# A change to a kernel

A Trainium2 kernel in raw Bass. Each change is traced through the code before it is run; then its result is given, and at the end why.

## The inputs

From the reference program:

~~~python
kernel_name = 'mk_decoder_preln_d4_seqx_r8_040d6f'
~~~

The reference program's inputs, by name, type and shape:

~~~text
x: float32 [8, 128, 128]
ctx_1024: float32 [8, 128, 128]
mask_BxS2_bf1: bool [8, 128]
L0_attn_ln_w: float32 [128]
L0_attn_ln_b: float32 [128]
L0_attn_W_in: float32 [128, 512]
L0_attn_conv_w: float32 [256, 1, 4]
L0_attn_conv_b: float32 [256]
L0_attn_W_xproj: float32 [256, 136]
L0_attn_W_dt: float32 [8, 256]
L0_attn_b_dt: float32 [256]
L0_attn_A_log: float32 [256, 64]
L0_attn_D: float32 [256]
L0_attn_W_out: float32 [256, 128]
L0_xattn_W_q: float32 [128, 128]
L0_xattn_W_kv: float32 [128, 256]
L0_xattn_W_c: float32 [128, 128]
L0_ffn_gate_weight: float32 [8, 128]
L0_ffn_w_gate: float32 [8, 64, 128]
L0_ffn_w_up: float32 [8, 64, 128]
L0_ffn_w_down: float32 [8, 128, 64]
L0_ffn_ws_gate: float32 [128, 128]
L0_ffn_ws_up: float32 [128, 128]
L0_ffn_ws_down: float32 [128, 128]
L1_attn_qkv_w: float32 [384, 128]
L1_attn_qkv_b: float32 [384]
L1_attn_proj_w: float32 [128, 128]
L1_attn_proj_b: float32 [128]
L1_attn_rel_pos_emb: float32 [255, 128]
L1_xattn_W: float32 [128, 256]
L1_xattn_b: float32 [128]
L1_ffn_Wg: float32 [128, 16]
L1_ffn_bg: float32 [16]
L1_ffn_bias: float32 [16]
L1_ffn_W1: float32 [16, 128, 256]
L1_ffn_b1: float32 [16, 256]
L1_ffn_W2: float32 [16, 256, 128]
L1_ffn_b2: float32 [16, 128]
L2_attn_wq: float32 [128, 128]
L2_attn_wk: float32 [128, 32]
L2_attn_wv: float32 [128, 32]
L2_attn_wo: float32 [128, 128]
L2_xattn_w_sim: float32 [384]
L2_xattn_b_sim: float32 [1]
L2_xattn_W_qv: float32 [512, 128]
L2_xattn_b_qv: float32 [128]
L2_ffn_ln1_w: float32 [128]
L2_ffn_ln1_b: float32 [128]
L2_ffn_ln2_w: float32 [128]
L2_ffn_ln2_b: float32 [128]
L2_ffn_Wqkv: float32 [128, 384]
L2_ffn_bqkv: float32 [384]
L2_ffn_Wo: float32 [128, 128]
L2_ffn_bo: float32 [128]
L2_ffn_gate_W: float32 [128, 8]
L2_ffn_fc1_w: float32 [8, 512, 128]
L2_ffn_fc1_b: float32 [8, 512]
L2_ffn_fc2_w: float32 [8, 128, 512]
L2_ffn_fc2_b: float32 [8, 128]
L3_attn_W_attn: float32 [128, 256]
L3_attn_b_attn: float32 [256]
L3_attn_W_k2: float32 [128, 128]
L3_attn_b_k2: float32 [128]
L3_attn_W_proj: float32 [128, 128]
L3_attn_b_proj: float32 [128]
L3_xattn_Wq: float32 [128, 128]
L3_xattn_bq: float32 [128]
L3_xattn_Wk: float32 [128, 128]
L3_xattn_bk: float32 [128]
L3_xattn_Wv: float32 [128, 128]
L3_xattn_bv: float32 [128]
L3_xattn_Wo: float32 [128, 128]
L3_xattn_bo: float32 [128]
L3_ffn_shared_up: float32 [512, 128]
L3_ffn_shared_gate: float32 [512, 128]
L3_ffn_shared_down: float32 [128, 512]
L3_ffn_routed_up: float32 [7, 512, 128]
L3_ffn_routed_gate: float32 [7, 512, 128]
L3_ffn_routed_down: float32 [7, 128, 512]
L3_ffn_router_w: float32 [7, 128]
~~~

## The kernel

This version passes the check below. Parts that the changes do not touch are left out, as marked.

~~~python
from contextlib import ExitStack
import numpy as np
import concourse.bass as bass
from concourse import mybir
F32 = mybir.dt.float32
BF16 = mybir.dt.bfloat16
U8 = mybir.dt.uint8
U32 = mybir.dt.uint32
I32 = mybir.dt.int32
ACT = mybir.ActivationFunctionType
ALU = mybir.AluOpType
AX = mybir.AxisListType
B, S, D = 8, 128, 128
T = B * S
HALF = 512
H, DH = 16, 8
HG = 4
NG = H // HG
EPS = 1e-5
NEG = -1.0e30
BIG = float(2 ** 30)
INNER, STATE, RANK, TAPS = 256, 64, 8, 4
IC = INNER // 128
FREQ = S // 2 + 1
PAIRS, QUADS = 64, 16
ROW = D + 2
BLOCKS = {"L1f": 31, "L2f": 23, "L3f": 22}
class Steps:
    def __init__(self, sem):
        self.sem, self.n, self.i, self.k = sem, 0, None, 0
    def inc(self, instruction):
        instruction.then_inc(self.sem, 1)
        if self.i is None:
            self.n += 1
            return self.n
        self.k += 1
        return self.i * self.per + (self.n + self.k)
    def done(self, engine, instruction):
        engine.wait_ge(self.sem, self.inc(instruction))
# ... lines 40 to 45 left out
class Tally:
    def __init__(self, sem):
        self.sem, self.n, self.base = sem, 0, 0
# ... lines 49 to 53 left out
class Ring:
    def __init__(self, sem, depth, spare=0):
        self.sem, self.depth, self.spare = sem, depth, spare
        self.start = depth + spare
    def ended(self, n):
        return n + (self.start + 1)
    def free(self, n):
        return n + (self.spare + 1)
def layout(name_shapes):
    table, at = {}, 0
    for name, n in name_shapes:
        table[name] = (at, n)
# ... lines 66 to 84 left out
         ("dft", S), ("dft_swapped", S), ("corr_same", S), ("corr_swapped", S), ("roll_same", S), ("roll_swapped", S),
         ("L3f_router", 7)]
ROWS = [("L1a_bv", D), ("L1a_bo", D), ("L1x_b", D), ("L1f_bg", 16), ("L1f_bias", 16), ("L2x_b", D), ("L2x_bsim", 1),
        ("L2f_bv", D), ("L2f_bo", D), ("L3a_bo", D),
        ("L3x_bq", D), ("L3x_bk", D), ("L3x_bv", D), ("L3x_bo", D)]
# ... lines 90 to 95 stand in the diff
        self.n_norm = self.n_attn = self.n_tail = self.n_moe = self.n_route = 0
        def sb(name, shape, dt=F32):
            return ctx.enter_context(nc.sbuf_tensor(name, shape, dt))
        def sem(name):
            return ctx.enter_context(nc.semaphore(name))
        self.X = sb("X", [S, B, D])
        self.XN = sb("XN", [S, B, D])
# ... lines 103 to 105 left out
        self.O = sb("O", [S, B, D])
        self.mamba_pack = sb("mamba_pack", [128, MAMBA_N])
        self.small_pack = sb("small_pack", [128, SMALL_N])
        self.row_pack = sb("row_pack", [128, ROWS_N])
        self.neghalf, self.scratch = sb("neghalf", [S, B]), sb("scratch", [S, 1])
        self.identb = sb("identb", [128, 128], BF16)
        self.causalb, self.strictb = sb("causalb", [S, S], BF16), sb("strictb", [S, S], BF16)
        self.flipb = sb("flipb", [S, S], BF16)
        self.causal = lambda g, b: [(self.identb[:], bcast_mid(self.causalb[:], HG))]
        self.strict = lambda g, b: [(self.identb[:], bcast_mid(self.strictb[:], HG))]
        self.onesb, self.not_earlierb = sb("onesb", [S, S], BF16), sb("not_earlierb", [S, S], BF16)
        self.run_on = sb("run_on", [128, 17 * 16])
        self.slots_set = sem("slots_set")
        self.rel = sb("rel", [128, 2, D])
        self.pos_bias = sb("pos_bias", [S, H, S])
        self.mask8 = sb("mask8", [128, T], U8)
        self.masked_cos, self.masked_sin = sb("masked_cos", [D, B, S]), sb("masked_sin", [D, B, S])
        self.q_mask, self.k_mask = sb("q_mask", [128, T], BF16), sb("k_mask", [128, T], BF16)
        self.bias_loaded = sem("bias_loaded")
        self.ctx_mean = sb("ctx_mean", [D, B])
        self.loaded_x, self.loaded_mamba, self.loaded_rest = sem("loaded_x"), sem("loaded_mamba"), sem("loaded_rest")
        self.loaded_small = sem("loaded_small")
        self.stored = sem("stored")
        self.pe_steps, self.act_steps = Steps(sem("pe_steps")), Steps(sem("act_steps"))
        self.dve_steps, self.pool_steps = Steps(sem("dve_steps")), Steps(sem("pool_steps"))
        self.stats_ready, self.rstd_ready = sem("stats_ready"), sem("rstd_ready")
        self.normed, self.turned = sem("normed"), sem("turned")
# ... lines 133 to 136 left out
        self.proj, self.evac = sem("proj"), sem("evac")
        self.n_proj = self.n_evac = self.n_values = 0
# ... lines 139 to 150 left out
        self.sb, self.sem = sb, sem
# ... lines 152 to 159 left out
    def w(self, name, rows=slice(0, 128)):
        for table, pack in ((MAMBA_AT, self.mamba_pack), (SMALL_AT, self.small_pack)):
            if name in table:
                at, n = table[name]
                return pack[rows, at:at + n]
        raise KeyError(name)
    def row(self, name):
        at, n = ROWS_AT[name]
        return self.row_pack[:, at:at + n]
def bcast_mid(ap, n):
    return ap.unsqueeze(1).to_broadcast([ap.shape[0], n, ap.shape[1]])
# ... lines 171 to 173 left out
    for _ in range(times):
        nc.tensor.matmul(out, m.identb[:], bcast_mid(m.identb[:], HG), start=True, stop=True)
def start_stage(nc, m):
    d = m.dram
    with nc.Block() as block:
        @block.sync
        def _(sp):
            sp.dma_start(m.X[:], d["x"]).then_inc(m.loaded_x, 16)
            sp.dma_start(m.mamba_pack[:], d["mamba"]).then_inc(m.loaded_mamba, 16)
            sp.dma_start(m.row_pack[:], d["rows"].to_broadcast([128, ROWS_N])).then_inc(m.loaded_rest, 16)
            sp.dma_start(m.CT[:], d["ctx_feat"]).then_inc(m.loaded_rest, 16)
            sp.dma_start(m.CTOK[:], d["ctx_tok"]).then_inc(m.loaded_rest, 16)
            sp.dma_start(m.rel[:], d["rel_pos"]).then_inc(m.loaded_rest, 16)
            sp.dma_start(m.mask8[:], d["mask"].to_broadcast([128, T])).then_inc(m.loaded_rest, 16)
        @block.gpsimd
        def _(pool):
            nc.gpsimd.memset(m.neghalf[:], -0.5)
        @block.tensor
        def _(pe):
            for ring in m.rings["tensor"]:
                pe.sem_inc(ring.sem, ring.start)
        @block.scalar
        def _(act):
            for ring in m.rings["scalar"]:
                act.sem_inc(ring.sem, ring.start)
        @block.vector
        def _(dve):
# ... lines 201 to 203 left out
            m.dve_steps.done(dve, nc.vector.memset(m.k_mask[:], 0.0))
            nc.vector.memset(m.q_mask[32:33, :], 1.0)
            nc.vector.memset(m.k_mask[32:33, :], BIG)
            dve.wait_ge(m.loaded_x, 16)
            dve.wait_ge(m.loaded_mamba, 16)
            nc.vector.tensor_copy(m.identb[:], m.w("ident"))
def norm_stage(nc, m, src, dst, weight=None, bias=None):
    with ExitStack() as ctx:
# ... lines 212 to 218 stand in the diff
        self.stats = ctx.enter_context(nc.sbuf_tensor(f"stats{n}", [S, B, 6], F32))
# ... lines 220 to 226 stand in the diff
        HB = B // 2
        def copy_turned(engine, half):
            out, in_ = m.XNT[:, half * HALF:(half + 1) * HALF], ps[:, half * HALF:(half + 1) * HALF]
            if engine is nc.vector:
                if weight is None:
# ... lines 232 to 239 left out
        def _(dve):
            for half in range(2):
# ... lines 242 to 246 left out
                dve.wait_ge(m.dve_steps.sem, v)
                for b in batches:
                    v = m.dve_steps.inc(nc.vector.bn_aggr(mv[:, b, :], stats[:, b, :]))
                dve.wait_ge(m.dve_steps.sem, v)
                bs = slice(half * HB, (half + 1) * HB)
                nc.vector.tensor_scalar(ve[:, bs], mv[:, bs, 1], EPS, None, ALU.add).then_inc(m.stats_ready, 1)
# ... lines 253 to 257 left out
            dve.wait_ge(m.turned, 2 * n + 1)
            copy_turned(nc.vector, 0)
        @block.gpsimd
        def _(pool):
            for half in range(2):
                bs = slice(half * HB, (half + 1) * HB)
                pool.wait_ge(m.stats_ready, 2 * n + half + 1)
                nc.gpsimd.tensor_tensor(rstd[:, bs], ve[:, bs], m.neghalf[:, bs], ALU.pow).then_inc(m.rstd_ready, 1)
# ... lines 266 to 271 left out
                t = nc.tensor.transpose(ps[:, b * S:(b + 1) * S], dst[:, b, :], m.w("ident"))
# ... lines 273 to 277 left out
        def _(act):
            act.wait_ge(m.turned, 2 * n + 2)
            copy_turned(nc.scalar, 1)
def project(nc, m, jobs):
    with ExitStack() as ctx:
        ps = [ctx.enter_context(nc.psum_tensor(f"proj_ps{m.n_proj}_{i}", [128, HALF], F32)) for i in range(4)]
        block = ctx.enter_context(nc.Block())
# ... lines 285 to 290 left out
        def _(pe):
            for u, (j, half) in enumerate(units):
                weights, sources = jobs[j][1:3]
                if u >= 4:
                    pe.wait_ge(m.evac, base_e + u - 3)
                for i, (w, s) in enumerate(zip(weights, sources)):
                    t = nc.tensor.matmul(ps[u % 4][0:w.shape[1], :], w, s[:, cols(half)], start=(i == 0),
                                         stop=(i == len(weights) - 1))
                t.then_inc(m.proj, 1)
        @block.scalar
        def _(act):
            for u, (j, half) in enumerate(units):
                out, weights, sources, bias, func = (*jobs[j], None)[:5]
# ... lines 304 to 313 left out
def attention_inputs(nc, m, parts, v_source=None, v_weight=None, v_bias=None, turn=None, fresh=False):
    call = m.n_proj
    slots = 2 if turn else 4
    units = [(j, half) for j in range(len(parts)) for half in range(2)]
    with ExitStack() as ctx:
        ps = [[ctx.enter_context(nc.psum_tensor(f"in_ps{call}_{i}_{k}", [128, HALF], F32))
               for k in range(2 if turn else 1)] for i in range(slots)]
# ... lines 321 to 324 left out
        block = ctx.enter_context(nc.Block())
# ... lines 326 to 349 left out
        def copy_values(half, with_bias):
            bs = slice(4 * half, 4 * half + 4)
            out, in_ = m.V[:, bs, :, 0:DH], heads(pv[:, bs, :])
            if with_bias:
                bias = v_bias.rearrange("p (h d) -> p h d", h=H).unsqueeze(1).to_broadcast([S, B // 2, H, DH])
# ... lines 355 to 373 left out
        def _(pool):
            if fresh:
                nc.gpsimd.memset(m.V[:, :, :, DH:DH + 1], 1.0)
                nc.gpsimd.memset(m.V[:, :, :, DH + 1:], 0.0)
            if turn:
                for u, (j, half) in enumerate(units):
                    pool.wait_ge(m.evac, base_e + u + 1)
                    out = parts[j][0][:, cols(half)].rearrange("p (b s) -> p b s", b=B // 2)
                    nc.gpsimd.tensor_tensor(out, out, swapped[u][:], ALU.add)
        @block.scalar
        def _(act):
            if not turn:
                for u, (j, half) in enumerate(units):
                    out, bias = parts[j][0][:, cols(half)], parts[j][3]
# ... lines 388 to 393 left out
def attend(nc, m, QT, KT, O, bias, beside=None):
# ... lines 395 to 397 left out
    UNITS = B * NG
    with ExitStack() as ctx:
        sb = lambda name, shape, dt=F32: ctx.enter_context(nc.sbuf_tensor(f"{name}_a{call}", shape, dt))
        ps = lambda name, shape: ctx.enter_context(nc.psum_tensor(f"{name}{call}", shape, F32))
# ... lines 402 to 409 left out
        block = ctx.enter_context(nc.Block())
        ident = m.w("ident")
        @block.gpsimd
        def _(pool):
            for b in range(B):
                if beside is not None and b >= 2:
                    beside(pool, b - 2)
                if b >= 2:
                    pool.wait_ge(m.scored, U0 + (b - 1) * NG)
                nc.gpsimd.tensor_tensor(KH[b % 2][:], bcast_mid(KT[:, b * S:(b + 1) * S], HG),
                                        bcast_last(m.w("head_mask"), S), ALU.mult).then_inc(m.kh_ready, 1)
# ... lines 421 to 512 left out
        def _(act):
            def exp(u):
# ... lines 515 to 517 left out
                for j in range(HG):
                    t = nc.scalar.activation(shifted[u % 4][:, j, :], scores[u % 4][:, j, :], ACT.Exp, scale=-1.0,
                                             bias=nmax[:, u % 4, j:j + 1])
                t.then_inc(m.exped, 1)
            def evacuate(b):
# ... lines 523 to 525 left out
                nc.scalar.activation(POs[b % 2][:], PO[:], ACT.Copy).then_inc(m.po_copied, 1)
# ... lines 527 to 533 left out
def out_project(nc, m, O, weight, bias_row=None, bias_times=1.0, target=None, norm=None):
    Y = m.X if target is None else target
    n = m.n_tail
    m.n_tail += 1
    with ExitStack() as ctx:
        OT = ctx.enter_context(nc.sbuf_tensor(f"OT{n}", [D, T], F32))
        ps = ctx.enter_context(nc.psum_tensor(f"tail_t{n}", [D, T], F32))
        py = ctx.enter_context(nc.psum_tensor(f"tail_y{n}", [S, B, D], F32))
        norm = Norm(nc, m, ctx, *(norm or (m.X, m.XN)))
        block = ctx.enter_context(nc.Block())
# ... lines 544 to 548 left out
        def _(pe):
            for b in range(B):
                t = nc.tensor.transpose(ps[:, b * S:(b + 1) * S], O[:, b, :], m.w("ident"))
                if b % 4 == 3:
                    t.then_inc(m.proj, 1)
            for b in range(B):
# ... lines 555 to 557 left out
                if b % 4 == 3:
                    t.then_inc(m.proj, 1)
        @block.scalar
        def _(act):
            for half in range(2):
                act.wait_ge(m.proj, base_p + half + 1)
                nc.scalar.activation(OT[:, halves[half]], ps[:, halves[half]], ACT.Copy).then_inc(m.evac, 1)
        @block.vector
        def _(dve):
            if bias_row is not None:
                m.dve_steps.done(dve, nc.vector.scalar_tensor_tensor(
                    out=Y[:], in0=bcast_mid(bias_row, B), scalar=bias_times, in1=Y[:], op0=ALU.mult, op1=ALU.add))
        def add(dve, half):
            dve.wait_ge(m.proj, base_p + 3 + half)
            bs = slice(4 * half, 4 * half + 4)
# ... lines 573 to 634 stand in the diff
        norm = Norm(nc, m, ctx, m.X, m.XN)
        block = ctx.enter_context(nc.Block())
        base = m.n_proj
        m.n_proj += 2
        @block.tensor
        def _(pe):
            for b in range(B):
                for k, (source, w) in enumerate(terms):
                    t = nc.tensor.matmul(py[:, b, :], source(b), w, start=(k == 0), stop=(k == len(terms) - 1))
                if b % 4 == 3:
                    t.then_inc(m.proj, 1)
        @block.vector
        def _(dve):
            if bias_row is not None:
                m.dve_steps.done(dve, nc.vector.tensor_tensor(m.X[:], m.X[:], bcast_mid(bias_row, B), ALU.add))
        def add(dve, half):
            dve.wait_ge(m.proj, base + half + 1)
            bs = slice(4 * half, 4 * half + 4)
            return m.dve_steps.sem, m.dve_steps.inc(
                nc.vector.tensor_tensor(m.X[:, bs, :], m.X[:, bs, :], py[:, bs, :], ALU.add))
        norm.emit(block, add)
def mamba_stage(nc, m):
    norm_stage(nc, m, m.X, m.XN)
    norm_stage(nc, m, m.XN, m.O, m.w("ln_w"), m.w("ln_b"))
    with ExitStack() as outer:
        sb = lambda name, shape, dt=F32: outer.enter_context(nc.sbuf_tensor(name, shape, dt))
        u, gate, delta, du = (sb(name, [128, IC, T]) for name in ("u", "gate", "delta", "du"))
        A = sb("A", [128, IC, STATE])
        A_pairs = sb("A_pairs", [128, IC, QUADS, 2, STATE])
        D_order = sb("D_order", [128, IC, 128])
        B2, C2 = sb("B2", [128, T]), sb("C2", [128, T])
# ... lines 666 to 673 stand in the diff
        ps = lambda name, rows=128: ctx.enter_context(nc.psum_tensor(name, [rows, HALF], F32))
        padded = [sb(f"padded{c}", [128, B, S + TAPS - 1]) for c in range(IC)]
        conv = sb("conv", [128, IC, T])
        dt_low = sb("dt_low", [RANK, T])
        low, e, w, ln_w = (m.small_pack[:, k * IC * T:(k + 1) * IC * T].rearrange("p (c t) -> p c t", c=IC)
# ... lines 679 to 692 left out
        HB = B // 2
        halves = range(2)
        block = ctx.enter_context(nc.Block())
        @block.sync
        def _(sp):
            for h in halves:
                sp.wait_ge(du_ready, h + 1)
                for c in range(IC):
                    rows = m.dram["du_rows"][h * HB:(h + 1) * HB, c, :, :].rearrange("b r t -> r b t")
                    sp.dma_start(rows, du[:, c, cols[h]].rearrange("r (b t) -> r b t", b=HB)).then_inc(du_stored[h], 16)
        @block.tensor
        def _(pe):
            for ps, at, done, copied in ((Xp, 0, x_done, x_copied), (Gp, INNER, g_done, g_copied)):
                for h in halves:
                    for c in range(IC):
                        if h:
                            pe.wait_ge(copied, c + 1)
                        weight = W_in[:, at + c * 128:at + (c + 1) * 128]
                        nc.tensor.matmul(ps[c][:], weight, m.XNT[:, cols[h]], start=True, stop=True).then_inc(done, 1)
# ... lines 712 to 730 left out
        def _(act):
# ... lines 732 to 745 left out
            for h in halves:
# ... lines 747 to 754 left out
                for c in range(IC):
                    act.wait_ge(delta_done, h * IC + c + 1)
                    nc.scalar.activation(delta[:, c, cols[h]], Dp[c][:], ACT.Identity,
                                         bias=m.w("b_dt")[:, c:c + 1]).then_inc(delta_copied, 1)
# ... lines 759 to 765 left out
        def _(dve):
# ... lines 767 to 805 left out
            for h in halves:
# ... lines 807 to 810 left out
                nc.vector.tensor_tensor(at(du, h), at(delta, h), at(u, h), ALU.mult).then_inc(du_ready, 1)
        @block.gpsimd
        def _(pool):
            for c in range(IC):
                nc.gpsimd.memset(padded[c][:, :, 0:TAPS - 1], 0.0).then_inc(pads_ready, 1)
            nc.gpsimd.tensor_tensor(m.X[:], m.X[:], m.XN[:], ALU.add)
            nc.gpsimd.memset(Cz[:], 0.0)
            pool.wait_ge(a_ready, 1)
            for c in range(IC):
# ... lines 820 to 859 stand in the diff
    with ExitStack() as ctx:
        sb = lambda name, shape, dt=F32: ctx.enter_context(nc.sbuf_tensor(name, shape, dt))
        h = [m.small_pack[:, 0:S * PAIRS], sb("h1", [128, S * PAIRS])[:]]
        at_token = [a.rearrange("p (x t) -> p x t", t=S) for a in h]
        flat = lambda a: a.rearrange("p b d -> p (b d)")
        ring = [flat(m.XN[:]), m.XNT[:], flat(m.O[:]), flat(m.masked_cos[:]), flat(m.masked_sin[:]),
                flat(m.pos_bias[:, 0:H // 2, :]), flat(m.pos_bias[:, H // 2:, :])]
        R = len(ring)
        ring = [a.rearrange("p (s i t) -> p s i t", s=2, i=4) for a in ring]
# ... lines 869 to 880 stand in the diff
            rows = m.dram["du_rows"]
            for k in range(TILES):
                b, c, side, q = place(k)
                if k % (TILES // 2) == 0:
                    sp.wait_ge(du_stored[k // (TILES // 2)], 16 * IC)
                if k >= R:
                    sp.wait_ge(scanned, k - R + 1)
                first = ((b * IC + c) * 128 + 64 * side + 8 * q) * S
                for j in range(2):
# ... lines 890 to 897 stand in the diff
                b = place(k)[0]
# ... lines 899 to 904 stand in the diff
                if p >= 2:
                    pe.wait_ge(scanned, 2 * p - DEEP + 2)
                else:
                    pe.wait_ge(zeroed, DEEP)
                    if p == 1:
                        pe.wait_ge(scanned, 1)
# ... lines 911 to 921 left out
            def gather(n, part):
                b = n // IC
                if part == 0:
                    pe.wait_ge(scanned, (n + 1) * PER)
# ... lines 926 to 934 left out
                if part == 2:
                    t.then_inc(summed, 1)
            def fill(n, slot):
                if slot and n:
                    pe.wait_ge(y_copied, n)
                out = YT[:, 2:4, :] if slot else Y[:, 2:4, :, :]
                for _ in range(2 if slot else 8):
                    nc.tensor.matmul(out, m.identb[:], m.q_mask[:, 0:2 * S], start=True, stop=True)
            def turn_back(n):
                b, c = n // IC, n % IC
                pe.wait_ge(sum_copied, n + 1)
                if n >= 2:
                    pe.wait_ge(y_copied, n - 1)
                for j in range(2):
                    rows = slice(64 * j, 64 * j + 64)
                    for half in range(2):
                        at = slice(64 * half, 64 * half + 64)
                        nc.tensor.matmul(YT[rows, n % 2, at], D_order[:, c, rows],
                                         u[:, c, b * S + 64 * half:b * S + 64 * half + 64], start=True, stop=False)
# ... lines 954 to 968 stand in the diff
                if b:
                    act.wait_ge(summed, IC * b)
                for j in range(2):
                    rows = slice(64 * j, 64 * j + 64)
                    first = Cz[rows, 0, j:j + 1]
                    window = bass.AP(first.tensor, first.offset, [first.ap[0], [16 * 32, 8], [34, 16]])
                    t = nc.scalar.activation(window, C2[rows, b * S:(b + 1) * S].rearrange("p (i m) -> p i m", i=8),
                                             ACT.Copy)
                t.then_inc(c_placed, 1)
            def copy_sum(n):
                act.wait_ge(summed, n + 1)
                nc.scalar.activation(Ys[n % 2][:], Y[:, n % 2, :, :], ACT.Copy).then_inc(sum_copied, 1)
            def copy_y(n):
                b, c = n // IC, n % IC
                if n == 0:
                    for stored in du_stored:
                        act.wait_ge(stored, 16 * IC)
                act.wait_ge(sum_turned, n + 1)
                nc.scalar.activation(du[:, c, b * S:(b + 1) * S], YT[:, n % 2, :], ACT.Copy).then_inc(y_copied, 1)
            place_c(0)
            for k in range(TILES + 11):
                if k < TILES:
                    act.wait_ge(multiplied, k + 1)
                    x = decay[k % DEEP][:, :, :, 1:S].rearrange("p s i t -> p (s i) t")
                    nc.scalar.activation(x, x, ACT.Exp).then_inc(decayed, 1)
                if k >= 15 and k % 8 == 7 and (k - 15) // 8 < UNITS:
                    copy_sum((k - 15) // 8)
                if k % 16 == 7 and 0 < k // 16 < B:
# ... lines 997 to 1006 stand in the diff
                dve.wait_ge(decayed, k + 1)
                dve.wait_ge(fed, k + 1)
                if n >= 2 and k % PER == 0:
                    dve.wait_ge(summed, n - 1)
# ... lines 1011 to 1016 stand in the diff
        self.onehot = onehot
        self.n = n = m.n_route
        m.n_route += 1
        self.EP = EP = 16 if E > 8 else 8
        sb = lambda name, shape, dt=F32: ctx.enter_context(nc.sbuf_tensor(f"{name}_r{n}", shape, dt))
# ... lines 1022 to 1024 left out
        self.ps = ps if ps is not None else ctx.enter_context(nc.psum_tensor(f"logits{n}", [S, B, EP], F32))
    def emit(self, block):
        nc, m, n, E, EP, kind, comb = self.nc, self.m, self.n, self.E, self.EP, self.kind, self.comb
        val, eq, best, index, indexf = self.val, self.eq, self.best, self.index, self.indexf
        wt, tmp, ps = self.wt, self.tmp, self.ps
# ... lines 1030 to 1091 left out
        def _(pe):
            for b in range(B):
                t = nc.tensor.matmul(ps[:, b, 0:E], m.XNT[:, b * S:(b + 1) * S], self.weight, start=True, stop=True)
            t.then_inc(m.logits_done, 1)
# ... lines 1096 to 1107 left out
def sparse_stage(nc, m, layer, routed, FC, kind, func, weights, source, rows=(), b2=None, gated=False, last=False,
                 residual=None, affine=None):
    E, EP = routed, 16 if routed > 8 else 8
# ... lines 1111 to 1114 left out
    F = FC * 128
# ... lines 1116 to 1122 left out
    slots = m.dram[f"slots_{layer}"]
    results = m.dram["results"][0:2 * T + NB * 128, :]
    with ExitStack() as ctx:
        sb = lambda name, shape, dt=F32: ctx.enter_context(nc.sbuf_tensor(f"{name}_s{call}", shape, dt))
        bank = lambda name: ctx.enter_context(nc.psum_tensor(f"{name}_s{call}", [128, HALF], F32))
        sem = lambda name: m.tally(name)
        onehot = sb("onehot", [S, EP, 16], BF16)
        seen, place, count = sb("seen", [S, N]), sb("place", [S, EP, 16]), sb("count", [S, EP, 16])
        blocks, ends, first = sb("blocks", [S, EP]), sb("ends", [S, EP]), sb("first", [S, EP])
# ... lines 1132 to 1134 left out
        W = [space[:, i * WIDTH:(i + 1) * WIDTH] for space in dead for i in range(space.shape[1] // WIDTH)]
        W += [sb(f"W{i}", [128, WIDTH])[:] for i in range(2)]
        DEEP = len(W)
# ... lines 1138 to 1143 left out
        Y = [bank(f"Y{i}") for i in range(2)]
# ... lines 1145 to 1155 left out
        norm = None if last else Norm(nc, m, ctx, m.X, m.XN)
# ... lines 1157 to 1162 left out
        turned, turned_copied, up_done, acted, hid_ready = (
            sem(n) for n in ("turned", "turned_copied", "up_done", "acted", "hid_ready"))
# ... lines 1165 to 1173 left out
        block = ctx.enter_context(nc.Block())
# ... lines 1175 to 1177 left out
            def _(pool):
                nc.gpsimd.tensor_tensor(m.X[:], m.X[:], residual[:], ALU.add).then_inc(residual_added.sem, residual_added.by(1))
# ... lines 1180 to 1296 left out
                    t = nc.tensor.transpose(norm.ps[0:EP, b * S:(b + 1) * S], comb[:, b, :], m.w("ident"))
# ... lines 1298 to 1320 left out
        def _(act):
# ... lines 1322 to 1330 left out
            else:
# ... lines 1332 to 1335 left out
                for j in range(NB):
# ... lines 1337 to 1339 left out
                    for fc in range(FC):
                        t = nc.scalar.activation(hid[j % HIDS][:, fc, :], G[j % UPS][:, fc * 128:(fc + 1) * 128], func,
                                                 bias=W[j % DEEP][:, down + F + fc:down + F + fc + 1])
                    t.then_inc(acted.sem, acted.by(1))
        @block.vector
        def _(dve):
# ... lines 1346 to 1369 left out
            def gate(u, out):
# ... lines 1371 to 1428 left out
            def _(dve):
                for half in range(2):
                    combine(dve, half)
# ... lines 1432 to 1439 left out
        sb = lambda name, shape, dt=F32: ctx.enter_context(nc.sbuf_tensor(f"{name}_f0", shape, dt))
# ... lines 1441 to 1443 left out
        at = lambda c: slice(c * 128, (c + 1) * 128)
# ... lines 1445 to 1479 left out
            def _(act):
                for u, (c, half) in enumerate(units):
                    act.wait_ge(m.proj, base_p + u + 1)
                    nc.scalar.activation(hid[:, c, cols(half)], G[u % 2][:], ACT.Silu)
                    nc.scalar.activation(up[:, c, cols(half)], U[u % 2][:], ACT.Copy).then_inc(m.evac, 1)
            @block.gpsimd
            def _(pool):
                for u, (c, half) in enumerate(units):
                    pool.wait_ge(m.evac, base_e + u + 1)
                    x = hid[:, c, cols(half)]
                    nc.gpsimd.tensor_tensor(x, x, up[:, c, cols(half)], ALU.mult).then_inc(hid_ready, 1)
# ... lines 1491 to 1509 left out
        sb = lambda name, shape, dt=F32: ctx.enter_context(nc.sbuf_tensor(f"{name}_x0", shape, dt))
# ... lines 1511 to 1528 left out
        attend(nc, m, QT, KT, m.O, bias=hidden, beside=split_bias)
    out_project(nc, m, m.O, m.w("L0x_o"))
def attention1(nc, m):
    with ExitStack() as ctx:
        sb = lambda name, shape, dt=F32: ctx.enter_context(nc.sbuf_tensor(f"{name}_a1", shape, dt))
# ... lines 1534 to 1536 left out
        attend(nc, m, QT, KT, m.O,
               bias=lambda g, b: [(m.flipb[:], part[:, g * HG:(g + 1) * HG, :]) for part in m.pos_parts])
# ... lines 1539 to 1548 left out
        sb = lambda name, shape, dt=F32: ctx.enter_context(nc.sbuf_tensor(f"{name}_a2", shape, dt))
# ... lines 1550 to 1553 left out
        attend(nc, m, QT, KT, m.O, bias=m.causal)
    out_project(nc, m, m.O, m.w("L2a_o"))
def bidirectional2(nc, m):
    with ExitStack() as outer:
        sb = lambda name, shape, dt=F32: outer.enter_context(nc.sbuf_tensor(f"{name}_x2", shape, dt))
# ... lines 1559 to 1565 left out
        with ExitStack() as ctx:
            sim = ctx.enter_context(nc.psum_tensor("sim", [S, B, S], F32))
            small = ctx.enter_context(nc.psum_tensor("small_x2", [S, 256], F32))
# ... lines 1569 to 1604 left out
                    nc.tensor.transpose(small[0:B, 128:256], best[:], m.w("ident")).then_inc(m.proj, 2)
                @block.scalar
                def _(act):
                    act.wait_ge(steps.sem, v["shift"])
                    nc.scalar.activation(P[:], P[:], ACT.Exp).then_inc(m.evac, 1)
                    act.wait_ge(steps.sem, v["bshift"])
                    nc.scalar.activation(batt[:], batt[:], ACT.Exp).then_inc(m.evac, 1)
        with ExitStack() as ctx:
            pt = ctx.enter_context(nc.psum_tensor("pt_x2", [S, T], F32))
            hat = ctx.enter_context(nc.psum_tensor("hat", [D, T], F32))
            small = ctx.enter_context(nc.psum_tensor("small2", [S, 256], F32))
# ... lines 1616 to 1621 left out
                    nc.tensor.transpose(small[:, 0:B], batt[:], m.w("ident", slice(0, B))[:, 0:B]).then_inc(m.proj, 1)
                    for b in range(B):
                        t = nc.tensor.transpose(pt[:, b * S:(b + 1) * S], P[:, b, :], m.w("ident"))
# ... lines 1625 to 1661 left out
def block2(nc, m):
    norm_stage(nc, m, m.XN, m.O, m.w("L2n1_w"), m.w("L2n1_b"))
    with ExitStack() as ctx:
        sb = lambda name, shape, dt=F32: ctx.enter_context(nc.sbuf_tensor(f"{name}_b2", shape, dt))
# ... lines 1666 to 1668 left out
        attend(nc, m, QT, KT, m.O, bias=m.causal)
    out_project(nc, m, m.O, m.w("L2f_o"), m.row("L2f_bo"), target=m.XN,
                norm=(m.XN, m.O, m.w("L2n2_w"), m.w("L2n2_b")))
# ... lines 1672 to 1675 left out
        sb = lambda name, shape, dt=F32: ctx.enter_context(nc.sbuf_tensor(f"{name}_a3", shape, dt))
# ... lines 1677 to 1680 left out
        attend(nc, m, QT, KT, m.O, bias=m.causal)
# ... lines 1682 to 1687 left out
                def _(pe):
                    for b in range(B):
                        t = nc.tensor.transpose(later[0:S - 1, b, :], m.XNT[:, b * S + 1:(b + 1) * S], m.w("ident"))
                    t.then_inc(m.proj, 1)
                @block.vector
                def _(dve):
                    dve.wait_ge(m.proj, base + 1)
                    v4 = lambda a: a.rearrange("p b (h d) -> p b h d", h=H)
                    for b in range(B):
                        heads = lambda a: a[0:S - 1, b, :].rearrange("p (h d) -> p h d", h=H)
                        nc.vector.tensor_tensor(m.V[0:S - 1, b, :, 0:DH], heads(later), heads(m.O), ALU.subtract)
        attend(nc, m, QT, K2T, O2, bias=m.strict)
        with nc.Block() as block:
            @block.vector
            def _(dve):
                nc.vector.scalar_tensor_tensor(out=m.O[:], in0=O2[:], scalar=m.w("row1"), in1=m.O[:], op0=ALU.mult,
                                               op1=ALU.add)
# ... lines 1705 to 1709 left out
        sb = lambda name, shape, dt=F32: outer.enter_context(nc.sbuf_tensor(f"{name}_x3", shape, dt))
# ... lines 1711 to 1758 left out
            def _(pe):
                pe.wait_ge(steps.sem, v["sums"])
                nc.tensor.matmul(pc[:], sums[:], m.w("corr_same"), start=True, stop=False)
                nc.tensor.matmul(pc[:], sums_swapped[:], m.w("corr_swapped"), start=False, stop=True).then_inc(m.proj, 1)
                pe.wait_ge(steps.sem, v["wvec"])
                nc.tensor.transpose(pw[:, 0:128], wvec[:], m.w("ident")).then_inc(m.proj, 1)
                pe.wait_ge(steps.sem, v["wT"])
                nc.tensor.matmul(pw[:, 128:256], m.w("dft"), wT[:], start=True, stop=True)
                nc.tensor.matmul(pw[:, 256:384], m.w("dft_swapped"), wT[:], start=True, stop=True).then_inc(m.proj, 1)
            @block.scalar
            def _(act):
                m.load_table(act, ACT.Exp)
                act.wait_ge(steps.sem, v["shift"])
                nc.scalar.activation(wt[:], wt[:], ACT.Exp).then_inc(m.evac, 2)
# ... lines 1773 to 1788 left out
        block = ctx.enter_context(nc.Block())
# ... lines 1790 to 1811 left out
        def _(dve):
            for k in range(3):
                for half in range(2):
                    dve.wait_ge(lin_done, 2 * k + half + 1)
                    bs = slice(4 * half, 4 * half + 4)
                    nc.vector.tensor_tensor(tok[k][:, bs, :], pl[k % 2][:, bs, :],
                                            bcast_mid(m.row("L3x_b" + "qkv"[k]), B // 2), ALU.add).then_inc(tok_ready, 1)
        @block.scalar
        def _(act):
            for u, (k, w, x, half) in enumerate(units):
                act.wait_ge(m.proj, base_p + u + 1)
                nc.scalar.activation(transforms[k][:, cols(half)], pt[u % 4][:], ACT.Copy).then_inc(m.evac, 1)
# ... lines 1824 to 1834 left out
            def _(sp):
                if stages < 3:
                    sp.wait_ge(m.bias_loaded, 16)
                if stages < N_STAGES:
                    for half in range(2):
                        bs = slice(half * (B // 2), (half + 1) * (B // 2))
                        sp.dma_start(dram["out"][:, bs, :], m.X[:, bs, :]).then_inc(m.stored, 16)
                sp.wait_ge(m.stored, 32)
# ... lines 1843 to 1845 left out
def pack(table, total, arrays, rows=128):
    out = np.zeros((rows, total), np.float32)
    for name, (at, n) in table.items():
# ... lines 1849 to 1858 left out
    row, at = 32 * g + 8 * q + 4 * j + r, 64 * j + 32 * (g // 2) + 8 * q + 4 * (g % 2) + r
# ... lines 1860 to 1951 left out
    rel = np.zeros((2 * S, D), np.float32)
# ... lines 1953 to 1961 left out
    gate, up, down = (np.concatenate([i[f"L3_ffn_routed_{n}"], i[f"L3_ffn_shared_{n}"][None]]).transpose(0, 2, 1)
                      for n in ("gate", "up", "down"))
# ... lines 1964 to 1967 left out
def kernel(**inputs):
# ... lines 1969 to 1982 left out
    dram = {name: nc.dram_tensor(name, list(v.shape), mybir.dt.from_np(v.dtype), kind="ExternalInput").ap()
            for name, v in arrays.items()}
    dram["rel_table"] = nc.dram_tensor("rel_table", [H, 2 * S], F32, kind="Internal").ap()
    dram["du_rows"] = nc.dram_tensor("du_rows", [B, IC, 128, S], F32, kind="Internal").ap()
    for layer, blocks in BLOCKS.items():
        dram[f"slots_{layer}"] = nc.dram_tensor(f"slots_{layer}", [blocks * 128, ROW], F32, kind="Internal").ap()
    dram["results"] = nc.dram_tensor("results", [2 * T + max(BLOCKS.values()) * 128, D], F32, kind="Internal").ap()
# ... lines 1990 to 1993 left out
~~~

## The check

Each version is built for the chip and then run in the instruction-level simulator with its race detector on. The run must end, and the outputs must be finite and agree with the reference within bounds. A version can fail by a data race, a semaphore race, a deadlock, NaN or inf, wrong values, a read of memory that it has not written, or a refusal by the build. The simulator fills memory that was never written with NaN and refuses most reads of bytes that still belong to an earlier tile.

## Change 1, to the kernel above

~~~diff
--- before.py
+++ after.py
@@ -90,6 +90,7 @@
 MAMBA_AT, MAMBA_N = layout(MAMBA)
 SMALL_AT, SMALL_N = layout(SMALL)
 ROWS_AT, ROWS_N = layout(ROWS)
+FIRST = SMALL_AT["rope2c"][0]
 class Model:
     def __init__(self, nc, ctx, dram):
         self.nc, self.dram = nc, dram
@@ -212,7 +213,7 @@
         norm = Norm(nc, m, ctx, src, dst, weight, bias)
         norm.emit(ctx.enter_context(nc.Block()))
 class Norm:
-    def __init__(self, nc, m, ctx, src, dst, weight=None, bias=None):
+    def __init__(self, nc, m, ctx, src, dst, weight=None, bias=None, ps=None):
         n = m.n_norm
         m.n_norm += 1
         self.nc, self.m, self.n, self.src, self.dst, self.weight, self.bias = nc, m, n, src, dst, weight, bias
@@ -220,7 +221,7 @@
         self.mv = ctx.enter_context(nc.sbuf_tensor(f"mv{n}", [S, B, 2], F32))
         self.ve = ctx.enter_context(nc.sbuf_tensor(f"ve{n}", [S, B], F32))
         self.rstd = ctx.enter_context(nc.sbuf_tensor(f"rstd{n}", [S, B], F32))
-        self.ps = ctx.enter_context(nc.psum_tensor(f"norm_ps{n}", [D, T], F32))
+        self.ps = ps if ps is not None else ctx.enter_context(nc.psum_tensor(f"norm_ps{n}", [D, T], F32))
     def emit(self, block, complete=None):
         nc, m, n, src, dst, ps = self.nc, self.m, self.n, self.src, self.dst, self.ps
         stats, mv, ve, rstd, weight, bias = self.stats, self.mv, self.ve, self.rstd, self.weight, self.bias
@@ -573,62 +574,6 @@
             return m.dve_steps.sem, m.dve_steps.inc(
                 nc.vector.tensor_tensor(Y[:, bs, :], Y[:, bs, :], py[:, bs, :], ALU.add))
         norm.emit(block, add)
-class EarlyWork:
-    def __init__(self, nc, m, ctx, ps):
-        self.nc, self.m, self.ps = nc, m, ps[0:H, 0:2 * S]
-        self.table = ctx.enter_context(nc.sbuf_tensor("table", [128, 2, H], F32))
-        self.tableT = ctx.enter_context(nc.sbuf_tensor("tableT", [H, 2 * S], F32))
-        self.mask = m.O[:].rearrange("p b d -> p (b d)")
-    def emit(self, block):
-        nc, m, table, tableT, mask, ps = self.nc, self.m, self.table, self.tableT, self.mask, self.ps
-        summed, turned, copied, stored = (m.sem(n) for n in ("table_summed", "table_turned", "table_copied",
-                                                             "table_stored"))
-        widened = m.sem("mask_widened")
-        tab = m.dram["rel_table"]
-        @block.sync
-        def _(sp):
-            sp.wait_ge(copied, 1)
-            sp.dma_start(tab, tableT[:]).then_inc(stored, 16)
-            sp.wait_ge(stored, 16)
-            sp.dma_start(m.pos_bias[:], bass.AP(tab.tensor, tab.offset, [[1, S], [2 * S, H], [1, S]])
-                         ).then_inc(m.bias_loaded, 16)
-            for layer in ("L1f", "L2f", "L3f"):
-                slots = m.dram[f"slots_{layer}"]
-                sp.dma_start(slots, m.dram["slots"][0:slots.shape[0], :]).then_inc(m.slots_set, 16)
-        @block.vector
-        def _(dve):
-            dve.wait_ge(m.loaded_rest, 80)
-            nc.vector.tensor_reduce(table[:], m.rel[:].rearrange("p c (h d) -> p c h d", h=H), AX.X,
-                                    ALU.add).then_inc(summed, 1)
-        @block.tensor
-        def _(pe):
-            pe.wait_ge(summed, 1)
-            for c in range(2):
-                t = nc.tensor.transpose(ps[:, c * 128:(c + 1) * 128], table[:, c, :], m.w("ident"))
-            t.then_inc(turned, 1)
-            pe.wait_ge(copied, 1)
-        @block.scalar
-        def _(act):
-            act.wait_ge(m.loaded_rest, 80)
-            nc.scalar.activation(mask, m.mask8[:], ACT.Copy).then_inc(widened, 1)
-            act.wait_ge(widened, 1)
-            nc.scalar.activation(m.q_mask[0:1, :], mask[0:1, :], ACT.Copy)
-            nc.scalar.activation(m.k_mask[0:1, :], mask[0:1, :], ACT.Copy, scale=-BIG)
-            act.wait_ge(turned, 1)
-            nc.scalar.activation(tableT[:], ps, ACT.Copy).then_inc(copied, 1)
-        @block.gpsimd
-        def _(pool):
-            nc.gpsimd.memset(m.onesb[:], 1.0)
-            m.pool_steps.done(pool, nc.gpsimd.memset(m.run_on[:], 1.0))
-            nc.gpsimd.memset(m.run_on[:, 0:16 * 16].rearrange("p (e g) -> p e g", g=16)[:, :, 0], 0.0)
-            pool.wait_ge(widened, 1)
-            pool.wait_ge(m.loaded_small, 16)
-            view = mask.rearrange("p (b s) -> p b s", b=B)
-            for out, name in ((m.masked_cos, "rope0c"), (m.masked_sin, "rope0s")):
-                nc.gpsimd.tensor_tensor(out[:], view, bcast_mid(m.w(name), B), ALU.mult)
-            for out, name in ((m.causalb, "causal"), (m.strictb, "strict"), (m.flipb, "flip")):
-                nc.gpsimd.tensor_copy(out[:], m.w(name))
-            nc.gpsimd.tensor_scalar(m.not_earlierb[:], m.w("causal"), 0.0, -1.0, ALU.is_gt, ALU.add)
 def add_products(nc, m, terms, bias_row=None):
     with ExitStack() as ctx:
         py = ctx.enter_context(nc.psum_tensor(f"sum_y{m.n_proj}", [S, B, D], F32))
@@ -666,8 +611,7 @@
         Cz = sb("Cz", [128, S, 32])
         du_stored = [m.sem(f"du_stored{h}") for h in range(2)]
         mamba_inputs(nc, m, u, gate, delta, du, A, A_pairs, D_order, B2, C2, Cz, du_stored)
-        scan_block(nc, m, u, delta, du, A_pairs, D_order, B2, C2, Cz, du_stored)
-        mamba_output(nc, m, gate, du)
+        scan_block(nc, m, u, gate, delta, du, A_pairs, D_order, B2, C2, Cz, du_stored)
 def mamba_inputs(nc, m, u, gate, delta, du, A, A_pairs, D_order, B2, C2, Cz, du_stored):
     with ExitStack() as ctx:
         sb = lambda name, shape, dt=F32: ctx.enter_context(nc.sbuf_tensor(name, shape, dt))
@@ -820,40 +764,7 @@
                 nc.gpsimd.tensor_tensor(A_pairs[:, c, :, :, :].rearrange("p i j n -> p (i j) n"),
                                         bcast_mid(A[:, c, :], 2 * QUADS), bcast_last(m.w("pair_rows"), STATE), ALU.mult)
                 nc.gpsimd.tensor_scalar(D_order[:, c, :], m.w("order"), m.w("Dskip")[:, c:c + 1], None, ALU.mult)
-def mamba_output(nc, m, gate, y):
-    W_out = m.w("W_out").rearrange("p (c n) -> p c n", c=IC)
-    with ExitStack() as ctx:
-        py = ctx.enter_context(nc.psum_tensor("mamba_y", [S, B, D], F32))
-        norm = Norm(nc, m, ctx, m.X, m.XN)
-        early = EarlyWork(nc, m, ctx, norm.ps)
-        gated = m.sem("mamba_gated")
-        block = ctx.enter_context(nc.Block())
-        base = m.n_proj
-        m.n_proj += 2
-        @block.vector
-        def _(dve):
-            for half in range(2):
-                at = slice(half * HALF, (half + 1) * HALF)
-                for c in range(IC):
-                    nc.vector.tensor_tensor(y[:, c, at], y[:, c, at], gate[:, c, at], ALU.mult).then_inc(gated, 1)
-        @block.tensor
-        def _(pe):
-            for b in range(B):
-                if b % 4 == 0:
-                    pe.wait_ge(gated, 2 * (b // 4 + 1))
-                for c in range(IC):
-                    t = nc.tensor.matmul(py[:, b, :], y[:, c, b * S:(b + 1) * S], W_out[:, c, :], start=(c == 0),
-                                         stop=(c == IC - 1))
-                if b % 4 == 3:
-                    t.then_inc(m.proj, 1)
-        early.emit(block)
-        def add(dve, half):
-            dve.wait_ge(m.proj, base + half + 1)
-            bs = slice(4 * half, 4 * half + 4)
-            return m.dve_steps.sem, m.dve_steps.inc(
-                nc.vector.tensor_tensor(m.X[:, bs, :], m.X[:, bs, :], py[:, bs, :], ALU.add))
-        norm.emit(block, add)
-def scan_block(nc, m, u, delta, du, A_pairs, D_order, B2, C2, Cz, du_stored):
+def scan_block(nc, m, u, gate, delta, du, A_pairs, D_order, B2, C2, Cz, du_stored):
     UNITS, PER, DEEP = B * IC, 8, 3
     TURNS = [0, 10, 21, 32]
     TILES = UNITS * PER
@@ -869,12 +780,25 @@
         Ys = [sb(f"Ys{k}", [128, 2, PAIRS]) for k in range(2)]
         decay = [ctx.enter_context(nc.psum_tensor(f"decay{k}", [128, 2, 4, S], F32)) for k in range(DEEP)]
         Y = ctx.enter_context(nc.psum_tensor("Y", [128, 4, 2, PAIRS], F32))
+        py = decay[2][:].rearrange("p s i t -> p (s i) t")
+        norm = Norm(nc, m, ctx, m.X, m.XN, ps=decay[0][:].rearrange("p s i t -> p (s i t)"))
+        table, tableT = sb("table", [128, 2, H]), sb("tableT", [H, 2 * S])
+        table_ps = Y[0:H, 2:4, :, :].rearrange("p a b c -> p (a b c)")
+        mask = m.O[:].rearrange("p b d -> p (b d)")
+        W_out = m.w("W_out").rearrange("p (c n) -> p c n", c=IC)
+        tab = m.dram["rel_table"]
+        base = m.n_proj
+        m.n_proj += 2
         YT = ctx.enter_context(nc.psum_tensor("YT", [128, 4, S], F32))
         spread_loaded = [m.sem(f"spread_loaded{k}") for k in range(R)]
         multiplied, decayed, fed, scanned, c_placed, summed, sum_copied, sum_turned, y_copied, zeroed = (
             m.sem(f"scan_{n}") for n in ("multiplied", "decayed", "fed", "scanned", "c_placed", "summed",
                                          "sum_copied", "sum_turned", "y_copied", "zeroed"))
+        table_summed, table_turned, table_copied, table_stored = (
+            m.sem(f"table_{n}") for n in ("summed", "turned", "copied", "stored"))
+        gated, widened, loaded_first = m.sem("mamba_gated"), m.sem("mask_widened"), m.sem("loaded_first")
         place = lambda k: (k // (2 * PER), k // PER % 2, k % 2, k % PER // 2)
+        free = lambda i: max(k for k in range(TILES) if k % R == i) + 1
         block = ctx.enter_context(nc.Block())
         @block.sync
         def _(sp):
@@ -890,8 +814,19 @@
                     sp.dma_start(ring[k % R][64 * j:64 * j + 64],
                                  bass.AP(rows.tensor, rows.offset + first + 4 * j * S,
                                          [[0, 64], [32 * S, 2], [S, 4], [1, S]])).then_inc(spread_loaded[k % R], 16)
+                if k == 2 * R:
+                    sp.wait_ge(table_copied, 1)
+                    sp.dma_start(tab, tableT[:]).then_inc(table_stored, 16)
             sp.wait_ge(summed, UNITS - 1)
-            sp.dma_start(m.small_pack[:], m.dram["small"]).then_inc(m.loaded_small, 16)
+            sp.dma_start(m.small_pack[:, 0:FIRST], m.dram["small"][:, 0:FIRST]).then_inc(loaded_first, 16)
+            sp.dma_start(m.small_pack[:, FIRST:], m.dram["small"][:, FIRST:]).then_inc(m.loaded_small, 16)
+            sp.wait_ge(table_stored, 16)
+            sp.wait_ge(scanned, free(6))
+            sp.dma_start(m.pos_bias[:], bass.AP(tab.tensor, tab.offset, [[1, S], [2 * S, H], [1, S]])
+                         ).then_inc(m.bias_loaded, 16)
+            for layer in ("L1f", "L2f", "L3f"):
+                slots = m.dram[f"slots_{layer}"]
+                sp.dma_start(slots, m.dram["slots"][0:slots.shape[0], :]).then_inc(m.slots_set, 16)
         @block.gpsimd
         def _(pool):
             for k in range(TILES):
@@ -899,6 +834,18 @@
                 pool.wait_ge(spread_loaded[k % R], 32 * (k // R + 1))
                 x = ring[k % R].rearrange("p s i t -> p (s i) t")
                 nc.gpsimd.tensor_tensor(x, x, bcast_mid(B2[:, b * S:(b + 1) * S], PER), ALU.mult).then_inc(fed, 1)
+            nc.gpsimd.memset(m.onesb[:], 1.0)
+            m.pool_steps.done(pool, nc.gpsimd.memset(m.run_on[:], 1.0))
+            nc.gpsimd.memset(m.run_on[:, 0:16 * 16].rearrange("p (e g) -> p e g", g=16)[:, :, 0], 0.0)
+            pool.wait_ge(widened, 1)
+            pool.wait_ge(loaded_first, 16)
+            view = mask.rearrange("p (b s) -> p b s", b=B)
+            for out, name, i in ((m.masked_cos, "rope0c", 3), (m.masked_sin, "rope0s", 4)):
+                pool.wait_ge(scanned, free(i))
+                nc.gpsimd.tensor_tensor(out[:], view, bcast_mid(m.w(name), B), ALU.mult)
+            for out, name in ((m.causalb, "causal"), (m.strictb, "strict"), (m.flipb, "flip")):
+                nc.gpsimd.tensor_copy(out[:], m.w(name))
+            nc.gpsimd.tensor_scalar(m.not_earlierb[:], m.w("causal"), 0.0, -1.0, ALU.is_gt, ALU.add)
         @block.tensor
         def _(pe):
             def multiply(p):
@@ -954,15 +901,43 @@
                         t = nc.tensor.matmul(YT[rows, n % 2, at], Ys[n % 2][:, half, :],
                                              m.w("alternate")[:, rows], start=False, stop=True)
                 t.then_inc(sum_turned, 1)
+            def project(b):
+                for c in range(IC):
+                    t = nc.tensor.matmul(py[:, b, :], du[:, c, b * S:(b + 1) * S], W_out[:, c, :], start=(c == 0),
+                                         stop=(c == IC - 1))
+                return t
             for p in range(TILES // 2 + 5):
                 if p < TILES // 2:
                     multiply(p)
+                if p == 0:
+                    pe.wait_ge(table_summed, 1)
+                    for c in range(2):
+                        t = nc.tensor.transpose(table_ps[:, c * 128:(c + 1) * 128], table[:, c, :], m.w("ident"))
+                    t.then_inc(table_turned, 1)
+                if p == 4:
+                    pe.wait_ge(table_copied, 1)
+                if p == TILES // 2 + 3:
+                    pe.wait_ge(gated, 2)
+                    for b in range(B // 2):
+                        t = project(b)
+                    t.then_inc(m.proj, 1)
+                if p == TILES // 2 + 4:
+                    pe.wait_ge(gated, 4)
+                    project(B - 4)
                 if p >= 8 and p % 4 == 0:
                     turn_back((p - 8) // 4)
+                if p == TILES // 2:
+                    for _ in range(8):
+                        nc.tensor.matmul(Y[:, 2:4, :, :].rearrange("p a b c -> p a (b c)"), m.identb[:],
+                                         bcast_mid(m.identb[:], 2), start=True, stop=True)
                 if p >= 5 and (p - 5) // 4 < UNITS and p % 4 != 0:
                     gather((p - 5) // 4, (p - 5) % 4)
                 if 5 <= p < TILES // 2 and p % 4 != 3:
                     fill((p - 5) // 4, p % 4)
+            project(B - 3)
+            project(B - 2)
+            pe.wait_ge(gated, 5)
+            project(B - 1).then_inc(m.proj, 1)
         @block.scalar
         def _(act):
             def place_c(b):
@@ -997,10 +972,33 @@
                     place_c(k // 16)
                 if k >= 18 and k % 8 == 2 and (k - 18) // 8 < UNITS:
                     copy_y((k - 18) // 8)
+                if k == 1:
+                    act.wait_ge(table_turned, 1)
+                    nc.scalar.activation(tableT[:], table_ps, ACT.Copy).then_inc(table_copied, 1)
+                if k == TILES + 3:
+                    act.wait_ge(scanned, free(2))
+                    nc.scalar.activation(mask, m.mask8[:], ACT.Copy).then_inc(widened, 1)
+                    act.wait_ge(widened, 1)
+                    nc.scalar.activation(m.q_mask[0:1, :], mask[0:1, :], ACT.Copy)
+                    nc.scalar.activation(m.k_mask[0:1, :], mask[0:1, :], ACT.Copy, scale=-BIG)
+        def gate_at(dve, c, first, end):
+            at = slice(first * S, end * S)
+            dve.wait_ge(y_copied, IC * (end - 1) + c + 1)
+            nc.vector.tensor_tensor(du[:, c, at], du[:, c, at], gate[:, c, at], ALU.mult).then_inc(gated, 1)
+        def add(dve, half):
+            if half == 1:
+                gate_at(dve, IC - 1, B - 1, B)
+            dve.wait_ge(m.proj, base + half + 1)
+            bs = slice(4 * half, 4 * half + 4)
+            return m.dve_steps.sem, m.dve_steps.inc(
+                nc.vector.tensor_tensor(m.X[:, bs, :], m.X[:, bs, :], py[:, bs, :], ALU.add))
         @block.vector
         def _(dve):
             for k in range(DEEP):
                 nc.vector.memset(decay[k][:, :, :, 0:1], 0.0).then_inc(zeroed, 1)
+            dve.wait_ge(m.loaded_rest, 80)
+            nc.vector.tensor_reduce(table[:], m.rel[:].rearrange("p c (h d) -> p c h d", h=H), AX.X,
+                                    ALU.add).then_inc(table_summed, 1)
             for k in range(TILES):
                 n, (_, _, side, q) = k // PER, place(k)
                 out = h[n % 2][:, (4 * side + q) * T:(4 * side + q + 1) * T]
@@ -1011,6 +1009,14 @@
                 nc.vector.tensor_tensor_scan(out, decay[k % DEEP][:].rearrange("p s i t -> p (s i t)"),
                                              ring[k % R].rearrange("p s i t -> p (s i t)"), 0.0, ALU.mult,
                                              ALU.add).then_inc(scanned, 1)
+            for c in range(IC):
+                gate_at(dve, c, 0, B // 2)
+            for c in range(IC):
+                gate_at(dve, c, B // 2, B - c)
+        norm.emit(block, add)
+        @block.gpsimd
+        def _(pool):
+            pool.wait_ge(m.loaded_small, 16)
 class Route:
     def __init__(self, nc, m, ctx, E, weight, kind, comb, rows=(), onehot=None, ps=None):
         self.nc, self.m, self.E, self.weight, self.kind, self.comb, self.rows = nc, m, E, weight, kind, comb, rows
~~~

### Trace

1. Hunks in order.
- `FIRST = SMALL_AT["rope2c"][0]`: a column of `small_pack`.
- `Norm` takes an optional `ps`.
- `EarlyWork` and `mamba_output` go, with their block.
- `scan_block` gains `gate`, `py` on `decay[2]`, norm `ps` on `decay[0]`, `table_ps` on `Y[0:16, 2:4]`, `mask` on `m.O`, `table`, `tableT`, and new semaphores.
- SP: table store at k=14, split small load, `pos_bias` load, slots.
- Pool: masks after the feeds.
- PE: table transposes, projections, eight warming matmuls.
- ACT: `tableT` copy at k=1, mask work at k=131.
- DVE: table reduce, gates, `add`, norm; a last pool wait.

2. Constants. `UNITS`=16, `PER`=8, `TILES`=128, `R`=7, `DEEP`=3. The last tiles by ring slot are 126 (slot 0), 127 (1), 121 (2), 122 (3), 123 (4), 124 (5), 125 (6). So `free(2)`=122, `free(3)`=123, `free(4)`=124, `free(6)`=126. PE runs p=0..68 and ACT k=0..138.

3. Table chain. DVE waits `loaded_rest` 80, which is the five start loads of 16, then reduces `rel`. PE at p=0, after `multiply(0)`, waits `table_summed` 1 and transposes [128,16] into [16,128] twice, giving 256 columns. ACT at k=1 needs `multiplied` 2, which p=0 has given, and then `table_turned`. PE p=1 waits `scanned` 1, which needs only tile 0. p=2 waits 3, so ACT k=2 must run after its copy, whose input was finished at p=0. No cycle arises.

4. Could the ACT read of `table_ps` collide with PE in Y's bank? PE at p=1..3 only multiplies into `decay`. At p=4 it waits `table_copied` 1. The first gather and fill are at p=5. The wait at p=4 separates them.

5. Store: SP at k=14 waits `table_copied`, and later `table_stored` 16 before `pos_bias` is read back. The PSUM skill page's rule against DMA on PSUM is not touched, since `tableT` is SBUF. The highest column read per head is 127+127=254, under 256. `pos_bias` is slots 5 and 6; `scanned` 126 covers tiles 124 and 125 as well.

6. PSUM space: three `decay` tiles at 4 KiB are six banks, and Y and YT one each: eight. The norm takes none. SBUF growth is 192+64+32+32+128+1024 bytes; the total cannot be formed because pack widths are left out.

7. Is `py` written while `decay[2]` is still in use? Its last tile is 125. PE at p=67 waits `gated` 2, and the gates stand after all 128 scans on the Vector queue, strict FIFO. Each scan waited `decayed`, so the ACT access is finished too. `decay[0]`, last tile 126, is written by norm transposes only after `normed`, later still.

8. Gates by hand. c=0, batches 0..3: `y_copied` 7. c=1: 8. Then c=0, 4..7: 2*7+1=15. c=1, 4..6: 2*6+1+1=14. Those are `gated` 1..4. In `add` half 1, c=1, batch 7 waits 16 and makes `gated` 5. Unit n=2b+c is copy n+1, so each threshold covers its last batch. `project(0..3)` follows 2; `project(4)`, 5 and 6 follow 4; `project(7)` follows 5. Each reads gated data.

9. Deadlock near the tail? p=64: `turn_back(14)` needs `sum_copied` 15 (ACT k=127) and gives `sum_turned` 15. ACT k=130 does `copy_y(14)`, `y_copied` 15. p=65: `gather(15,0)` waits `scanned` 128. p=67: `gated` 2 needs `y_copied` 8, long past; then `summed` 16. ACT k=135 copies the sum. PE p=68 waits `gated` 4, needing `y_copied` 15 from k=130, which does not depend on p=68. `turn_back(15)` then sees `sum_copied` 16; ACT k=138 gives `y_copied` 16. DVE had passed `add` half 0 on `proj` base+1, then gates. PE finishes 5 and 6, waits `gated` 5, and gives base+2. Everything drains.

10. Bank conflicts at the tail. `add` half 0 reads the first bank of `decay[2]` while PE writes batches 4..6, the second bank. `add` half 1 waits base+2. `turn_back(15)` writes YT's bank: `sum_copied` 16 at k=135 comes after `copy_y(14)` at k=130 on ACT. The bank is quiet.

11. Warming matmuls at p=64: output [128,2,128], moving `bcast_mid(m.identb[:], 2)` the same shape. `start=True` clears the bits of Y's bank. `gather(14)` ended at p=63, and `gather(15)` begins at p=65, so no open group is broken. `copy_sum(14)` is finished, since `turn_back(14)` stands just ahead.

12. ACT at k=131 writes `m.O` after `scanned` 122, and tile 121 was slot 2's last user. `mask8` is ordered through `table_turned` from DVE's wait for 80. `q_mask[0:1]` is read by the fills, the last at p=62; ACT k=127 waited `summed` 15 from p=63. The Tensor skill page says matmuls complete in program order, so these reads are over. The `q_mask` reads of `mask` sit behind `widened` 1.

13. Small load. SP waits `summed` 15. h[0] lies in `small_pack`, and unit 14 is its last use; unit 15 uses `h1`. So both parts may land. Pool waits `loaded_first` 16 only, then reads "rope0c", "rope0s", "causal", "strict" and "flip". Are all below `FIRST`? The list that orders them is left out; the printed tail holds only dft, corr, roll and the router. The name `rope2c` suggests a later layer, but this stays open. The separate semaphores avoid a mixed count.

14. `W_out`, `ident`: the removed PE code used them with no `loaded_small` wait while the load was issued in the block before, and `ident` feeds `identb` after `loaded_mamba`. PE reads of them here meet no overwritten bytes if both sit in `mamba_pack`, which the start-stage use of `ident` shows and the old unguarded `W_out` read implies.

15. Pool. `masked_cos` and `masked_sin` wait 123 and 124. The rstd work follows them; it can be delayed by SP and ACT events from steps 9, 12 and 13, none of which waits on the norm. XN is slot 0 and XNT slot 1; DVE reaches the norm past scan 127 and behind its own wait on `proj` base+1, which PE gives after waiting `gated` 2, and ACT's copy waits `turned`. The last pool block waits `loaded_small` 16, so both loads land before the block ends. `bias_loaded` is awaited by a reader whose lines are left out, as is `slots_set`.

16. Forecast. No traced place fails. The riskiest new access is `py` over `decay[2]`, closed by `pe.wait_ge(gated, 2)` behind the last scan; the open points are the layout behind `FIRST` and SBUF room. A pass is expected.

Verdict before the run: it passes the check (chance of passing: 83 in 100).

### Result

The version passed the check. It also gave the right result on a Trainium2 chip.

## Why change 1 passed

A near version failed with a data race:

~~~text
RaceCondition: Single-core race (core 0)
WRITE(q_mask) without proper synchronization with prior op READ(q_mask) which is PE instruction #3310, but this WRITE is only synchronized with PE instructions through #3302.
Prior Instruction I-4546 :  PE Matmult out=[dt.float32@Y_set+256:[[512, 128], [1, 256]]] in=[dt.bfloat16@q_mask_set:[[1024, 128], [1, 256]], dt.bfloat16@identb_set:[[128, 128], [1, 128]]] start_tensor_calc=True stop_tensor_calc=True tile_size=(128, 128) tile_position=(0, 0) 
Current Instruction I-5055 : ACT Activation wait:S[mask_widened]>=1 out=[dt.bfloat16@q_mask_set:[[1024, 1], [1, 1024]]] in=[dt.float32@O_set:[[1024, 1], [1, 1024]], 0, 1, 0] func=ActivationFunctionType.Copy 
~~~

From that version to this one:

~~~diff
--- before.py
+++ after.py
@@ -928,5 +928,7 @@
                     turn_back((p - 8) // 4)
                 if p == TILES // 2:
-                    fill(UNITS - 1, 0)
+                    for _ in range(8):
+                        nc.tensor.matmul(Y[:, 2:4, :, :].rearrange("p a b c -> p a (b c)"), m.identb[:],
+                                         bcast_mid(m.identb[:], 2), start=True, stop=True)
                 if p >= 5 and (p - 5) // 4 < UNITS and p % 4 != 0:
                     gather((p - 5) // 4, (p - 5) % 4)
@@ -1013,4 +1015,7 @@
                 gate_at(dve, c, B // 2, B - c)
         norm.emit(block, add)
+        @block.gpsimd
+        def _(pool):
+            pool.wait_ge(m.loaded_small, 16)
 class Route:
     def __init__(self, nc, m, ctx, E, weight, kind, comb, rows=(), onehot=None, ps=None):
~~~

The weak place is the Activation write `nc.scalar.activation(m.q_mask[0:1, :], mask[0:1, :], ACT.Copy)` at k=131, moved into the scan while PE is still running matmuls. Its last order with PE is `copy_y(14)` at k=130, which waits `sum_turned` 15 from `turn_back(14)` at p=64. A PE read of `q_mask` issued after that is covered by no wait.

The near version had such reads: `fill(UNITS - 1, 0)` follows `turn_back(14)` in the same p=64 and issues eight matmuls with `m.q_mask` as moving operand. The message fits: PE is synchronized through #3302, the read is #3310, and the gap is eight. #3302 is likely the end of `turn_back(14)`, and #3310 the last fill.

This version issues eight matmuls with `bcast_mid(m.identb[:], 2)` instead, so no PE matmul after #3302 in this block reads `q_mask`. The last `q_mask` fill is at p=62, since the loop asks `p < TILES // 2` and `p % 4 != 3`. `gather(14, 2)` at p=63 then gives `summed` 15, awaited by `copy_sum(14)` at k=127. The rule deciding the near case, a write needs a wait covering prior reads on another engine, comes from the message. The added Pool wait on `loaded_small` is not named by it, and its removal alone is not run.

The trace in hindsight. The forecast was right. Step 12 decided it: last `q_mask` fill at p=62, `summed` 15 from p=63, awaited at k=127. Step 11 also saw that the p=64 matmuls read `identb`. Steps 13 and 14 rested on left-out lines: which names lie below `FIRST`, and that `W_out` sits in `mamba_pack`. Step 6 left SBUF room open. The passing build settles the room, and the correct result supports the layout.

To carry over. When a write of a shared operand moves into a pipelined block, find the last semaphore the writer has awaited from each reader engine, then look for reads issued after it, warming or filler matmuls included.
